# A change to a kernel

A Trainium2 kernel in raw Bass. Each change is traced through the code before it is run; then its result is given, and at the end why.

## The inputs

From the reference program:

~~~python
kernel_name = 'mk_lm_tower_d4_tok_ids256_r4_7a4506'
~~~

The reference program's inputs, by name, type and shape:

~~~text
x: int32 [64, 256]
itok_BS_0_255: int32 [64, 256]
itok_BS_0_511: int32 [64, 256]
itok_BS_0_127: int32 [64, 256]
itok_BS_0_63: int32 [64, 256]
itok_BS_0_3: int32 [64, 256]
L0_tok_E_et: float32 [64, 16]
L0_tok_E_fc: float32 [64, 16]
L0_tok_E_sc: float32 [128, 16]
L0_tok_E_of: float32 [128, 16]
L0_tok_E_tt: float32 [64, 16]
L0_tok_E_rc: float32 [4, 16]
L0_tok_W: float32 [64, 96]
L0_tok_b: float32 [64]
L0_tok_gamma: float32 [64]
L0_tok_beta: float32 [64]
L0_attn_Wq: float32 [64, 64]
L0_attn_Wk: float32 [64, 64]
L0_ffn_gamma: float32 [64]
L0_ffn_beta: float32 [64]
L0_ffn_Wr: float32 [64, 8]
L0_ffn_br: float32 [8]
L0_ffn_W1: float32 [8, 64, 128]
L0_ffn_b1: float32 [8, 128]
L0_ffn_W2: float32 [8, 128, 64]
L0_ffn_b2: float32 [8, 64]
L1_attn_w_qkv: float32 [64, 192]
L1_attn_b_qkv: float32 [192]
L1_attn_w_proj: float32 [64, 64]
L1_attn_b_proj: float32 [64]
L1_ffn_Wr: float32 [64, 8]
L1_ffn_br: float32 [8]
L1_ffn_W1: float32 [8, 64, 128]
L1_ffn_b1: float32 [8, 128]
L1_ffn_W2: float32 [8, 128, 64]
L1_ffn_b2: float32 [8, 64]
L1_ffn_gamma: float32 [64]
L1_ffn_beta: float32 [64]
L2_attn_WQ: float32 [64, 512]
L2_attn_WK: float32 [64, 512]
L2_attn_WV: float32 [64, 512]
L2_attn_Wout: float32 [512, 64]
L2_attn_bout: float32 [64]
L2_ffn_W_gat: float32 [64, 16]
L2_ffn_att_src: float32 [4, 4]
L2_ffn_att_dst: float32 [4, 4]
L2_ffn_b_gat: float32 [16]
L2_ffn_ln_gamma: float32 [16]
L2_ffn_ln_beta: float32 [16]
L2_ffn_W1: float32 [4, 64, 128]
L2_ffn_b1: float32 [4, 128]
L2_ffn_W2: float32 [4, 128, 64]
L2_ffn_b2: float32 [4, 64]
L2_ffn_edge_index: int32 [2, 262144]
L3_attn_w_qkv: float32 [64, 192]
L3_attn_w_proj: float32 [64, 64]
L3_attn_b_proj: float32 [64]
L3_attn_slopes: float32 [8]
L3_ffn_gate_w: float32 [64, 16]
L3_ffn_gate_b: float32 [16]
L3_ffn_w1: float32 [16, 64, 128]
L3_ffn_w2: float32 [16, 64, 128]
L3_ffn_w3: float32 [16, 128, 64]
~~~

## The kernel

This version passes the check below. Parts that the changes do not touch are left out, as marked.

~~~python
from contextlib import ExitStack
import concourse.bass as bass
from concourse import mybir
F32 = mybir.dt.float32
BF16 = mybir.dt.bfloat16
I32 = mybir.dt.int32
ACT = mybir.ActivationFunctionType
ALU = mybir.AluOpType
AX = mybir.AxisListType
ds = bass.ds
P = 128
D = 64
B, S = 64, 256
TOKENS = B * S
TILES = TOKENS // P
TPB = S // P
BIG = 1e30
def bc(ap, axis, n):
    shape = list(ap.shape)
    shape.insert(axis, n)
    return ap.unsqueeze(axis).broadcast_to(shape)
# ... lines 22 to 24 left out
def chain(eng, sem, i=0, per=0, base=0):
    n = [0]
    def link(ins):
        n[0] += 1
        ins.then_inc(sem, 1)
        eng.wait_ge(sem, base + i * per + n[0])
    link.count = n
    return link
# ... lines 33 to 39 left out
    def sb(self, name, shape, dt=F32):
        return self.ctx.enter_context(self.nc.sbuf_tensor(f"{self.name}_{name}", shape, dt))
    def ps(self, name, shape, dt=F32):
        return self.ctx.enter_context(self.nc.psum_tensor(f"{self.name}_{name}", shape, dt))
    def sem(self, name):
        s = self.nc.alloc_semaphore(f"{self.name}_{name}")
        self.sems.append(s)
        return s
# ... lines 48 to 55 left out
        made = st.sem("made")
        with nc.Block() as block:
            @block.vector
            def _(v):
                nc.vector.memset(g.XT[D:P, :], 0.0)
# ... lines 61 to 73 left out
def embed(nc, g, ids, tables, W, b):
# ... lines 75 to 78 left out
    NG = len(groups)
# ... lines 80 to 91 left out
        scale = st.sb("scale", [D, 1])
# ... lines 93 to 96 left out
        F, left = st.sb("F", [P, NG, D]), st.sb("left", [P, NG, D])
# ... lines 98 to 106 left out
        cleared, loaded, own = st.sem("cleared"), st.sem("loaded"), st.sem("vec_own")
# ... lines 108 to 117 left out
            def _(sp):
                sp.dma_start(w[:], W).then_inc(loaded, 16)
                sp.dma_start(bias[:], b.partition_broadcast(P)).then_inc(loaded, 16)
                sp.wait_ge(cleared, 1)
                for n, grp in enumerate(groups):
                    for m, k in enumerate(grp):
                        sp.dma_start(eg[64 * m:64 * m + V[k], n, EMB * k:EMB * (k + 1)], tables[k]).then_inc(loaded, 16)
# ... lines 125 to 146 left out
            def _(act):
                for k, t in enumerate(ids):
                    act.dma_start(ids32[k:k + 1, :], t.rearrange("b s -> (b s)").unsqueeze(0)).then_inc(ids_in, 16)
                for i in range(NI):
                    if i >= 2:
                        act.wait_ge(hot_full, 2 * (i - 1))
                    for k in range(2):
                        act.wait_ge(spread_full, 2 * i + k + 1)
                        nc.scalar.copy(spread[:, i % 2, 2 * k:2 * k + 2, :], spread_p[k][:]).then_inc(spread_moved, 1)
# ... lines 156 to 246 left out
def layernorm(nc, g, name, src, gamma=None, beta=None, keep=None, transposed=False, add=None, packed=False, doubled=False):
# ... lines 248 to 258 left out
        params, own = st.sem("params"), st.sem("vec_own")
# ... lines 260 to 266 left out
                def _(sp):
                    for c in range(2 * NI):
                        sp.wait_ge(evacuated, 4 + 2 * (c + 1))
                        s = slice(c * HT * P, (c + 1) * HT * P)
                        sp.dma_start(g.XT[D:P, s], g.XT[0:D, s]).then_inc(doubled_in, 16)
                    sp.wait_ge(doubled_in, 16 * 2 * NI)
            if gamma is not None:
                @block.sync
                def _(sp):
                    sp.dma_start(gam[:], gamma.partition_broadcast(P)).then_inc(params, 16)
                    sp.dma_start(bet[:], beta.partition_broadcast(P)).then_inc(params, 16)
# ... lines 278 to 359 left out
    made = st.sem("rev_made")
# ... lines 361 to 398 left out
        loaded, own, part_full = st.sem("loaded"), st.sem("vec_own"), st.sem("part_full")
# ... lines 400 to 407 left out
            def _(sp):
                sp.dma_start(w[0:D, :], Wr).then_inc(loaded, 16)
                sp.dma_start(w[D:P, :], Wr).then_inc(loaded, 16)
                sp.dma_start(bias[:], br.partition_broadcast(P)).then_inc(loaded, 16)
            @block.tensor
            def _(pe):
                pe.wait_ge(loaded, 48)
                for m in range(PAIRS):
                    for odd in range(2):
                        half = slice(D * odd, D * odd + D)
                        mm = nc.tensor.matmul(pl[:, odd, m, :], g.XT[half, m * P:(m + 1) * P], w[half, :], start=True, stop=True)
                    if (m + 1) % step == 0:
                        mm.then_inc(part_full, 1)
                gates.tensor(pe)
# ... lines 422 to 444 left out
            def _(pool):
                parts["pool"](pool)
                gates.gpsimd()
            @block.scalar
            def _(act):
                if probs:
                    act.wait_ge(shifted, 1)
                    nc.scalar.activation(L, L, ACT.Exp).then_inc(exped, 1)
                else:
                    parts["act"](act)
                gates.scalar(act)
# ... lines 456 to 491 left out
    made = st.sem("rev_made")
# ... lines 493 to 513 left out
def experts(nc, g, name, W1, W2, b1=None, b2=None, Wg=None, target=None):
    E, _, F = W1.shape
    U = 512
    NB = TOKENS // (2 * U)
# ... lines 518 to 520 left out
    halves = [slice(0, D), slice(D, P)]
# ... lines 522 to 537 left out
        loaded, cleared, picked, own = st.sem("loaded"), st.sem("cleared"), st.sem("picked"), st.sem("vec_own")
# ... lines 539 to 541 left out
        LOADS = 5 if gated else 10
# ... lines 543 to 667 left out
                def add(i):
                    v.wait_ge(y_turned, i + 1)
                    h = target[:, 8 * i:8 * i + 8, :].rearrange("p t d -> p (t d)")
                    nc.vector.tensor_tensor(h, h, yt[:], ALU.add).then_inc(y_added, 1)
# ... lines 672 to 687 left out
    def sb(name, shape, dt=F32):
        return ctx.enter_context(nc.sbuf_tensor(name, shape, dt))
    g.H = sb("H", [P, TILES, D])
    g.X = sb("X", [P, TILES, D])
    g.XT = sb("XT", [P, TOKENS])
    g.GT = sb("GT", [P, TOKENS], BF16)
    g.ident, g.ones = sb("ident", [P, P]), sb("ones", [P, P])
    g.identb = sb("identb", [P, P], BF16)
    g.eps, g.lane = sb("eps", [P, 1]), sb("lane", [P, 1])
# ... lines 697 to 703 left out
            def _(sp):
                for q in range(4):
                    t = slice(q * TILES // 4, (q + 1) * TILES // 4)
                    sp.dma_start(o[:, t, :], g.H[:, t, :]).then_inc(stored, 16)
                sp.wait_ge(stored, 64)
def attn0(nc, g, I):
    layernorm(nc, g, "ln_a0", g.H, keep=g.X, transposed=True)
    scale = D ** -0.5
# ... lines 712 to 715 left out
        prob = st.sb("prob", [P, 2, TPB, S])
# ... lines 717 to 728 left out
            def _(sp):
                sp.dma_start(wq[:], I["L0_attn_Wq"]).then_inc(loaded, 16)
                sp.dma_start(wk[:], I["L0_attn_Wk"]).then_inc(loaded, 16)
# ... lines 732 to 805 left out
def attn2(nc, g, I):
    layernorm(nc, g, "ln_ac", g.H, transposed=True, doubled=True)
    HEADS = 8
    HP = HEADS // 2
    NB = 4
    scale = float((D / HEADS) ** -0.5)
    halves = [slice(0, D), slice(D, P)]
    with Stage(nc, "attc") as st:
# ... lines 814 to 828 left out
        prob = spare[:, 4096:4096 + 2 * 2 * TPB * S].rearrange("p (k n a s) -> p k n a s", k=2, n=2, a=TPB)
# ... lines 830 to 846 left out
        with nc.Block() as block:
# ... lines 848 to 860 left out
            def _(pool):
                nc.gpsimd.memset(bout[:], 0.0).then_inc(pool_made, 1)
                pool.wait_ge(pool_made, 1)
                nc.gpsimd.tensor_copy(pair_sum[0:D, :], g.ident[0:D, 0:D]).then_inc(pool_made, 1)
                pool.wait_ge(pool_made, 2)
                nc.gpsimd.tensor_copy(pair_sum[D:P, :], g.ident[D:P, D:P]).then_inc(pool_made, 1)
            @block.tensor
            def _(pe):
# ... lines 869 to 903 left out
                def scores(b, hp):
# ... lines 905 to 931 left out
                def weigh(b, hp):
                    pe.wait_ge(probT_ready, 4 * b + hp + 1)
                    if hp == 0 and b:
                        pe.wait_ge(o_moved, b)
                    for j in range(TPB):
                        for n, half in enumerate(halves):
                            m = nc.tensor.matmul(op[half, 0:S], xB[:, b % NB, j, (2 * hp + n) * D:(2 * hp + n + 1) * D],
                                                 probT[:, hp % 2, n, j, :], start=hp + j == 0, stop=hp == HP - 1 and j == 1)
                    m.then_inc(pv_done, 1)
# ... lines 941 to 977 left out
            def _(act):
# ... lines 979 to 996 left out
                def turned_exps(b, hp):
# ... lines 998 to 1000 left out
                    nc.scalar.activation(probT[:, hp % 2].rearrange("p n j s -> p n (j s)"), sct[:], ACT.Exp,
                                         scale=scale).then_inc(probT_ready, 1)
# ... lines 1003 to 1059 left out
                def add(b):
                    v.wait_ge(o_turned, b + 1)
                    h = g.H[:, b * TPB:(b + 1) * TPB, :].rearrange("p a d -> p (a d)")
                    vec.tensor_tensor(h, h, ott, ALU.add).then_inc(h_added, 1)
# ... lines 1064 to 1083 left out
def narrow_attention(nc, g, name, w_qkv, w_proj, b_proj, b_qkv=None, slopes=None, neighbours=31):
    layernorm(nc, g, "ln_" + name, g.H, transposed=True)
    HEADS, DH = 8, D // 8
    linear = slopes is not None
    scale = DH ** -0.5
    def cols(u):
        return slice(u * P, (u + 1) * P) if linear else slice(u, S, 2)
    with Stage(nc, name) as st:
        wqk, wkv, wp = st.sb("wqk", [P, P]), st.sb("wkv", [P, P]), st.sb("wp", [P, D])
        bp = st.sb("bp", [P, D])
# ... lines 1094 to 1096 left out
        vs = st.sb("vs", [P, 2, 2, D])
# ... lines 1098 to 1100 left out
        oT = st.sb("oT", [P, 2, S])
# ... lines 1102 to 1108 left out
        if linear:
            vp = st.ps("vp", [P, 2, S // 2])
            stp = st.ps("stp", [D, D])[:]
            decay = st.sb("decay", [P, HEADS, P])
            dist = st.sb("dist", [P, P])
            nslope, nslope_p = st.sb("nslope", [P, HEADS]), st.sb("nslope_p", [P, 1])
            kdec, qdec_t = st.sb("kdec", [P, HEADS]), st.sb("qdec_t", [P, P])
            tmp8, mine, left = st.sb("tmp8", [P, HEADS]), st.sb("mine", [P, HEADS]), st.sb("left", [P, 1])
            pos = st.sb("pos", [P, P])
            Kd, state, qd = st.sb("Kd", [P, D]), st.sb("state", [P, D]), st.sb("qd", [P, 2, P])
        else:
            mask = st.sb("mask", [P, 4, P], BF16)
            maskf = st.sb("maskf", [P, P])
            prob = st.sb("prob", [P, 2, HEADS, P])
# ... lines 1123 to 1130 left out
        if linear:
            tabs, exped, state_full, state_ready, qd_ready, kd_ready = (
                st.sem(n) for n in ("tabs", "exped", "state_full", "state_ready", "qd_ready", "kd_ready"))
# ... lines 1134 to 1136 left out
        LOADS = 4 + (1 if linear else 3)
# ... lines 1138 to 1150 left out
        with nc.Block() as block:
# ... lines 1152 to 1169 left out
            def _(pool):
# ... lines 1171 to 1176 left out
                for t, pat, mul in ((headsf[:], [[-DH, HEADS], [1, D]], 0), (headsp[:], [[-DH, HEADS]], 1)):
                    then(nc.gpsimd.affine_select(out=t, in_=t, compare_op=ALU.is_ge, fill=0.0, base=0, pattern=pat,
                                                 channel_multiplier=mul))
                    then(nc.gpsimd.affine_select(out=t, in_=t, compare_op=ALU.is_ge, fill=0.0, base=DH - 1,
                                                 pattern=[[-a, c] for a, c in pat], channel_multiplier=-mul))
                if linear:
                    then(nc.gpsimd.iota(dist[:], pattern=[[1, P]], base=0, channel_multiplier=-1,
                                        allow_small_or_imprecise_dtypes=True))
                    then(nc.gpsimd.iota(pos[:], pattern=[[1, P]], base=0, channel_multiplier=0,
                                        allow_small_or_imprecise_dtypes=True))
                    pool.wait_ge(exped, HEADS)
                    nc.gpsimd.affine_select(out=decay[:], in_=decay[:], compare_op=ALU.is_ge, fill=0.0, base=0,
                                            pattern=[[0, HEADS], [1, P]], channel_multiplier=-1).then_inc(tabs, 1)
                else:
                    r, short = neighbours // 2, P - neighbours
                    lo, hi = maskf[:, 0:short], maskf[:, neighbours:P]
                    then(nc.gpsimd.affine_select(out=lo, in_=lo, compare_op=ALU.is_ge, fill=-BIG, base=r,
                                                 pattern=[[1, short]], channel_multiplier=-1))
                    then(nc.gpsimd.affine_select(out=hi, in_=hi, compare_op=ALU.is_ge, fill=-BIG, base=r - neighbours,
                                                 pattern=[[-1, short]], channel_multiplier=1))
# ... lines 1197 to 1207 left out
            def _(pe):
# ... lines 1209 to 1223 left out
                def scores(b, k, u):
# ... lines 1225 to 1249 left out
                def weigh(b, k, u):
# ... lines 1251 to 1266 left out
                def project(b, k):
                    pe.wait_ge(o_moved, 2 * b + 2 + 2)
                    for a in range(TPB):
                        m = nc.tensor.matmul(pp[:, a, :], oT[:, k, a * P:(a + 1) * P], wp[:], start=True, stop=True)
                    m.then_inc(proj_done, 1)
# ... lines 1272 to 1302 left out
            def _(act):
# ... lines 1304 to 1307 left out
                if linear:
                    act.wait_ge(tabs, 4)
                    for h in range(HEADS):
                        nc.scalar.activation(decay[:, h, :], dist[:], ACT.Exp, scale=nslope[:, h:h + 1]).then_inc(exped, 1)
                    nc.scalar.activation(kdec[:], tmp8[:], ACT.Exp).then_inc(exped, 1)
                    nc.scalar.activation(qdec_t[0:D], pos[0:D], ACT.Exp, scale=nslope_p[0:D]).then_inc(exped, 1)
# ... lines 1314 to 1316 left out
                def move_qk(b, k):
                    act.wait_ge(qkv_full, b + 1 + 2)
                    act.wait_ge(s_full, 2 * b + 2)
                    if linear:
                        nc.scalar.mul(q_s[0:D, k, :], qkp[0:D], scale).then_inc(qk_moved, 1)
                        nc.scalar.copy(kT[0:D, k, :], qkp[D:P]).then_inc(qk_moved, 1)
                    else:
                        nc.scalar.activation(q_s[0:D, k, :], qkp[0:D], ACT.Identity, bias=bq[:]).then_inc(qk_moved, 1)
                        nc.scalar.activation(kT[0:D, k, :], qkp[D:P], ACT.Identity, bias=bk[:]).then_inc(qk_moved, 1)
                def exps(b, u):
                    act.wait_ge(max_ready, 2 * b + u + 1)
                    act.wait_ge(turned, 2 * b + u + 1)
                    for h in range(HEADS):
                        m = nc.scalar.activation(prob[:, u, h, :], sp_[u][:, h, :], ACT.Exp, bias=nm[:, u, h:h + 1],
                                                 scale=scale, accum_out=rs[:, u, h:h + 1])
                    m.then_inc(s_read, 1)
                def move_weights(b, u):
                    act.wait_ge(pv_done, 2 * b + u + 3)
                    act.wait_ge(turned, 2 * b + u + 1 + 2)
                    nc.scalar.copy(weights[:, u], pt[:]).then_inc(w_ready, 1)
                def move_o(b, k, u):
                    act.wait_ge(proj_done, b + 1)
                    act.wait_ge(pv_done, 2 * b + u + 1 + 4)
                    nc.scalar.copy(oT[0:D, k, cols(u)], otp[:, u * P:(u + 1) * P]).then_inc(o_moved, 1)
# ... lines 1341 to 1362 left out
            def _(v):
                for t, value in zeroed + ones:
                    nc.vector.memset(t, value).then_inc(cleared, 1)
                v.wait_ge(cleared, NCLEAR)
                v.wait_ge(loaded, 16 * LOADS)
                v.wait_ge(built, NBUILT)
                v.sem_inc(s_full, 4)
# ... lines 1370 to 1373 left out
                if linear:
# ... lines 1375 to 1377 left out
                    link = chain(v, own)
                    nc.vector.tensor_scalar(nslope[:], nslope[:], -1.0, None, ALU.mult).then_inc(tabs, 1)
                    nc.vector.tensor_scalar(dist[:], dist[:], 0.0, None, ALU.max).then_inc(tabs, 1)
                    v.wait_ge(tabs, 2)
                    link(nc.vector.tensor_scalar(left[:], g.lane[:], -1.0, float(P), ALU.mult, ALU.add))
                    nc.vector.tensor_scalar(tmp8[:], nslope[:], left[:], None, ALU.mult).then_inc(tabs, 1)
                    link(nc.vector.tensor_tensor(mine[:], nslope[:], headsp[:], ALU.mult))
                    nc.vector.reduce_sum(nslope_p[:], mine[:], AX.X).then_inc(tabs, 1)
                    v.wait_ge(exped, HEADS + 2)
                    v.wait_ge(tabs, 5)
                else:
                    v.sem_inc(turned, 2)
                def maxima(b, u):
                    v.wait_ge(s_full, 2 * b + u + 1 + 4)
                    nc.vector.tensor_reduce(mx[:, u], sp_[u][:], AX.X, ALU.max).then_inc(maxed, 1)
                    v.wait_ge(maxed, 2 * b + u + 1)
                    nc.vector.tensor_scalar(nm[:, u], mx[:, u], -scale, None, ALU.mult).then_inc(max_ready, 1)
                def normalize(b, u):
# ... lines 1396 to 1398 left out
                    nc.vector.tensor_tensor(prob[:, u], prob[:, u], bc(rr[:, u], 2, P), ALU.mult).then_inc(normed, 1)
                def take_v(b, k):
                    v.wait_ge(qkv_full, b + 1 + 2)
                    if not linear:
                        v.wait_ge(qk_moved, 2 * b + 4)
                    v.wait_ge(vm_ready, 2 * b + 2)
                    for u in range(2):
                        if linear:
                            nc.vector.tensor_copy(vs[:, k, u, :], vp[:, u, D:2 * D]).then_inc(v_ready, 1)
                        else:
                            nc.vector.tensor_tensor(vs[:, k, u, :], vp[:, u, D:2 * D], bv[:], ALU.add).then_inc(v_ready, 1)
                    if linear:
                        if not (isinstance(b, int) and b == 0):
                            v.wait_ge(state_full, b)
                        nc.vector.tensor_tensor(Kd[:].rearrange("p (h d) -> p h d", h=HEADS),
                                                vp[:, 0, 0:D].rearrange("p (h d) -> p h d", h=HEADS),
                                                bc(kdec[:], 2, DH), ALU.mult).then_inc(kd_ready, 1)
                def mask_queries(b, k):
                    v.wait_ge(qk_moved, 2 * b + 2 + 2)
                    v.wait_ge(s_full, 2 * b + 2)
                    nc.vector.tensor_tensor(Qm[0:D, k], bc(q_s[0:D, k, :], 1, HEADS), bc(headsp[0:D], 2, S),
                                            ALU.mult).then_inc(qm_ready, 1)
                    if linear:
                        v.wait_ge(pv_done, 2 * b + 2)
                        nc.vector.tensor_tensor(qd[0:D, k, :], q_s[0:D, k, P:S], qdec_t[0:D], ALU.mult).then_inc(qd_ready, 1)
                def decayed(b, u):
                    v.wait_ge(s_full, 2 * b + u + 1 + 4)
                    v.wait_ge(pv_done, 2 * b + u + 3)
                    nc.vector.tensor_tensor(weights[:, u], sp_[u][:], decay[:], ALU.mult).then_inc(w_ready, 1)
                def take_state(b):
                    v.wait_ge(state_full, b + 1)
                    v.wait_ge(pv_done, 2 * b + 4)
                    nc.vector.tensor_tensor(state[0:D].rearrange("p (h d) -> p h d", h=HEADS),
                                            stp.rearrange("p (h d) -> p h d", h=HEADS), bc(headsp[0:D], 2, DH),
                                            ALU.mult).then_inc(state_ready, 1)
                def add(b):
                    v.wait_ge(proj_done, b + 1 + 2)
                    nc.vector.tensor_tensor(out[:], pp, bc(bp[:], 1, TPB), ALU.add).then_inc(added, 1)
                    v.wait_ge(added, b + 2)
                    h = g.H[:, ds(b * TPB, TPB), :]
                    nc.vector.tensor_tensor(h, h, out[:], ALU.add).then_inc(own, 1)
                def sequence(b, k, first=False, last=False):
                    if linear:
                        decayed(b, 0)
                        take_state(b)
                        decayed(b, 1)
                    else:
                        normalize(b, 0)
                        maxima(b, 1)
                    if not last:
                        take_v(b + 1, 1 - k)
                        mask_queries(b + 1, 1 - k)
                    if linear:
                        add(b)
                    else:
                        normalize(b, 1)
                        if not last:
                            maxima(b + 1, 0)
                        if not first:
                            add(b - 1)
                        if last:
                            v.wait_ge(own, B - 1)
                            add(b)
                take_v(0, 0)
                mask_queries(0, 0)
                if not linear:
                    maxima(0, 0)
                pipeline(v, sequence)
def attn1(nc, g, I):
# ... lines 1468 to 1475 stand in the diff
        w, bias = st.sb("w", [P, E]), st.sb("bias", [B, E])
        mean = st.sb("mean", [P, B])
        rw, load, hot, tmp, gt = (st.sb(n, [B, 1, E]) for n in ("rw", "load", "hot", "tmp", "gt"))
        mx, rs = st.sb("mx", [B, 1]), st.sb("rs", [B, 1])
        diag = st.sb("diag", [B, B, E])
        G = st.sb("G", [P, TILES, E])
        rest = st.sb("rest", [P, TILES, E])
        small = st.ps("small", [P, 2, E])
        spread = st.ps("spread", [P, B, E])
        loaded, own = st.sem("loaded"), st.sem("vec_own")
        mean_ready, product, probs_ready, diag_ready = (st.sem(n) for n in ("mean_ready", "product", "probs_ready", "diag_ready"))
        shifted, exped = st.sem("shifted"), st.sem("exped")
        gates = GateSplit(nc, g, st, E, rest[:])
        with nc.Block() as block:
            parts = {}
            @block.sync
            def _(sp):
                sp.dma_start(w[0:D, :], Wr).then_inc(loaded, 16)
                sp.dma_start(w[D:P, :], Wr).then_inc(loaded, 16)
                sp.dma_start(bias[:], br.partition_broadcast(B)).then_inc(loaded, 16)
            @block.tensor
            def _(pe):
                pe.wait_ge(loaded, 48)
                pe.wait_ge(mean_ready, 1)
                nc.tensor.matmul(small[0:B, 0, :], mean[:], w[:], start=True, stop=True).then_inc(product, 1)
                pe.wait_ge(probs_ready, 1)
                nc.tensor.matmul(small[0:B, 1, :], g.ones[0:B, 0:B], rw[:, 0, :], start=True, stop=True).then_inc(product, 1)
                pe.wait_ge(diag_ready, 1)
                nc.tensor.matmul(spread[:], g.ones[0:B, :], diag[:], start=True, stop=True).then_inc(product, 1)
                gates.tensor(pe)
            @block.vector
            def _(v):
                link = chain(v, own)
                def softmax(turn):
                    link(nc.vector.tensor_reduce(mx[:], rw[:], AX.XY, ALU.max))
                    nc.vector.tensor_scalar(rw[:], rw[:], mx[:], None, ALU.subtract).then_inc(shifted, 1)
                    v.wait_ge(exped, turn)
                    link(nc.vector.tensor_reduce(rs[:], rw[:], AX.XY, ALU.add))
                    link(nc.vector.reciprocal(rs[:], rs[:]))
                link(nc.vector.reduce_sum(mean[:], g.XT[:, 0:TOKENS // 2].rearrange("d (b q) -> d b q", q=P), AX.X))
                nc.vector.tensor_scalar(mean[:], mean[:], 1.0 / S, None, ALU.mult).then_inc(mean_ready, 1)
# ... lines 1517 to 1522 left out
                link(nc.vector.tensor_scalar(load[:, 0, :], small[0:B, 1, :], float(S), None, ALU.mult))
# ... lines 1524 to 1530 left out
                nc.vector.tensor_tensor(diag[:], bc(g.ident[0:B, 0:B], 2, E), bc(gt[:, 0, :], 1, B), ALU.mult).then_inc(diag_ready, 1)
                v.wait_ge(product, 3)
                link(nc.vector.tensor_copy(G[:].rearrange("p (b a) e -> p b a e", a=TPB), bc(spread[:], 2, TPB)))
                gates.vector(v, link, G[:])
            @block.gpsimd
            def _(pool):
                parts["pool"](pool)
                gates.gpsimd()
            @block.scalar
            def _(act):
                for turn in range(2):
                    act.wait_ge(shifted, turn + 1)
                    nc.scalar.activation(rw[:], rw[:], ACT.Exp).then_inc(exped, 1)
                parts["act"](act)
                gates.scalar(act)
def ffn1(nc, g, I):
    layernorm(nc, g, "ln_f1", g.H, keep=g.X, transposed=True, packed=True)
    route_sequences(nc, g, "routb", I["L1_ffn_Wr"], I["L1_ffn_br"], 8)
    experts(nc, g, "expb", I["L1_ffn_W1"], I["L1_ffn_W2"], I["L1_ffn_b1"], I["L1_ffn_b2"], target=g.X)
    layernorm(nc, g, "ln_out1", g.X, I["L1_ffn_gamma"], I["L1_ffn_beta"], add=g.H)
EDGES = 262144
ROW = EDGES // P
# ... lines 1553 to 1555 left out
def sort_edges(nc, g, keys, edges):
    NB = ROW // P
    ROW_BITS = ROW.bit_length() - 1
    LEVELS = EDGES.bit_length() - 1
    flat = g.X[:].rearrange("p t d -> p (t d)")
    with Stage(nc, "sort") as st:
# ... lines 1562 to 1575 left out
        T, back = st.ps("T", [P, NB, P]), st.ps("back", [P, NB, P])
        landed = flat[:, 3 * ROW:4 * ROW]
        loaded, own, ready, turned, flipped, copied = (
            st.sem(n) for n in ("loaded", "vec_own", "ready", "turned", "flipped", "copied"))
        def halves(buf, half):
            s = buf.rearrange("p (n two h) -> p n two h", two=2, h=half)
            return s[:, :, 0, :], s[:, :, 1, :]
        with nc.Block() as block:
            @block.sync
            def _(sp):
                rows = edges.rearrange("two (p f) -> two p f", p=P)
                sp.dma_start(bufs[0].bitcast(I32), rows[0]).then_inc(loaded, 16)
                sp.dma_start(dst[:], rows[1]).then_inc(loaded, 16)
            @block.scalar
            def _(act):
                for n, k in enumerate(range(ROW_BITS + 1, LEVELS + 1)):
                    act.wait_ge(ready, 2 * n + 1)
                    if n:
                        act.wait_ge(turned, 2 * n)
                    nc.scalar.activation(signed, current[n], ACT.Copy, scale=flip[:, k:k + 1]).then_inc(flipped, 1)
                    for part, (bank, half) in enumerate(((T, 1 << (k - ROW_BITS - 1)), (back, ROW // 2))):
                        act.wait_ge(turned, 2 * n + part + 1)
                        act.wait_ge(ready, 2 * n + part + 1)
                        nc.scalar.copy(halves(landed, half)[1], halves(bank[:].rearrange("p c q -> p (c q)"), half)[1]).then_inc(copied, 1)
            @block.tensor
            def _(pe):
                for n in range(LEVELS - ROW_BITS):
                    pe.wait_ge(flipped, n + 1)
                    for c in range(NB):
                        m = nc.tensor.transpose(T[:, c, :], signed[:, c * P:(c + 1) * P], g.ident[:])
                    m.then_inc(turned, 1)
                    pe.wait_ge(ready, 2 * n + 2)
                    for c in range(NB):
                        m = nc.tensor.transpose(back[:, c, :], across[n][:, c * P:(c + 1) * P], g.ident[:])
                    m.then_inc(turned, 1)
            @block.vector
            def _(v):
                link = chain(v, own)
                at = [0]
                def put():
                    at[0] ^= 1
                    return bufs[at[0]]
                def step(src, half, mirrored=False, done=None, second=None):
                    low, high = halves(put(), half)
                    a, b = halves(src, half)
                    if mirrored:
                        b = b[:, :, ::-1]
                    if second is not None:
                        b = halves(second, half)[1]
                    nc.vector.tensor_tensor(low, a, b, ALU.min)
                    last = nc.vector.tensor_tensor(high, a, b, ALU.max)
# ... lines 1627 to 1630 left out
                    return bufs[at[0]]
# ... lines 1632 to 1665 left out
ST = 2 * HEADS2 + CH
class Gat:
    def __init__(self, nc, g, ctx):
        def sb(name, shape, dt=F32):
            return ctx.enter_context(nc.sbuf_tensor("gat_" + name, shape, dt))
# ... lines 1671 to 1688 left out
def locate_runs(nc, g, q):
    COLS = 16
    SPREAD = (COLS, COLS // 2)
    with Stage(nc, "runs") as st:
        low, high = q.src_row, q.keep
        lane = st.sb("iota", [P, COLS, P], BF16)
# ... lines 1695 to 1702 left out
        own, made, values_ready, spread_ready, hot_ready, counted, passed, copied, summed, ends_ready, ends_out = (
# ... lines 1704 to 1706 left out
        with nc.Block() as block:
            @block.gpsimd
            def _(pool):
                nc.gpsimd.iota(lane[:], pattern=[[0, COLS], [1, P]], base=0, channel_multiplier=0,
                               allow_small_or_imprecise_dtypes=True).then_inc(made, 1)
                nc.gpsimd.memset(ones[:].bitcast(F32), 0.0).then_inc(made, 1)
                nc.gpsimd.memset(tri[:], 1.0).then_inc(made, 1)
                nc.gpsimd.iota(node[:], pattern=[[P, TILES]], base=0, channel_multiplier=1,
                               allow_small_or_imprecise_dtypes=True).then_inc(made, 1)
                pool.wait_ge(made, 4)
                nc.gpsimd.affine_select(out=tri[:], in_=tri[:], compare_op=ALU.is_gt, fill=0.0, base=0,
                                        pattern=[[1, P]], channel_multiplier=-1).then_inc(made, 1)
# ... lines 1719 to 1734 left out
            def _(act):
                act.wait_ge(values_ready, 1)
                with act.Fori(0, NI) as i:
                    for k in range(2):
                        act.wait_ge(hot_ready, 2 * i + k + 1)
                        for side, values in enumerate((low, high)):
                            n = SPREAD[side]
                            m = nc.scalar.copy(spread[:, k, side, :n], bc(values[:, ds((2 * i + k) * COLS, n)], 2, P))
                        m.then_inc(spread_ready, 1)
            @block.sync
            def _(sp):
                sp.wait_ge(ends_ready, 1)
                with nc.allow_non_contiguous_dma(reason="two columns, turned"):
                    sp.dma_start(q.t_edge_dst.rearrange("two p -> p two"), ends[:]).then_inc(ends_out, 16)
                sp.wait_ge(ends_out, 16)
# ... lines 1750 to 1801 left out
def node_logits(nc, g, q, W, att_src, att_dst):
    with Stage(nc, "nodes") as st:
# ... lines 1804 to 1811 left out
        own, loaded, cleared, full, tabled, out, zeroed, scattered, gathered, firsts_out = (
# ... lines 1813 to 1838 left out
            def _(pe):
                pe.wait_ge(loaded, 64)
                for t in range(TILES):
                    half, c = slice(D * (t % 2), D * (t % 2) + D), t // 2
                    m = nc.tensor.matmul(hp[:, t % 2, c, :], g.XT[half, c * P:(c + 1) * P], w[half, :], start=True, stop=True)
                m.then_inc(full, 1)
# ... lines 1845 to 1881 left out
class RunningSoftmax:
# ... lines 1883 to 1886 left out
        self.decay = st.sb("decay", [parts, C, HEADS2])
        self.addend = st.sb("addend", [parts, C, HEADS2 + CH])
    def maxima(self, v, link, out, before, e, keep):
        C = self.C
# ... lines 1891 to 1898 left out
    def sums(self, v, link, out, before, keep, values, weights=None):
        C = self.C
# ... lines 1901 to 1917 left out
def edge_softmax(nc, g, q):
    C = 64
    NI = ROW // (2 * C)
    with Stage(nc, "edges") as st:
# ... lines 1922 to 1927 left out
        state = g.GT[:].bitcast(F32)[:, 0:2 * C * ST].rearrange("p (k c r) -> p k c r", k=2, r=ST)
        soft = RunningSoftmax(st, P, C)
        own, idx_ready, rows_used, passed, diff_ready, exped, state_ready, starts_used = (
# ... lines 1931 to 1950 left out
            def _(pool):
                with pool.Fori(0, NI) as i:
                    for k in range(2):
                        pool.wait_ge(idx_ready, 2 * i + k + 1)
                        wait_apart(pool, rows_used, 2 * i + k + 1, passed)
                        for c in range(C):
                            nc.gpsimd.indirect_dma_start(
                                out=rows[:, k, c, :], out_offset=None, in_=q.t_table,
                                in_offset=bass.IndirectOffsetOnAxis(ap=idx[:, k, c:c + 1], axis=0)).then_inc(gathered[k], 16)
            @block.scalar
            def _(act):
                with act.Fori(0, NI) as i:
                    for k in range(2):
                        act.wait_ge(diff_ready, 2 * i + k + 1)
                        nc.scalar.activation(soft.diff[:], soft.diff[:], ACT.Exp).then_inc(exped, 1)
# ... lines 1966 to 2011 left out
def carry_states(nc, g, q):
    with Stage(nc, "carry") as st:
# ... lines 2014 to 2018 left out
        mine, prior = st.sb("mine", [P, 1], I32), st.sb("prior", [P, 1], I32)
# ... lines 2020 to 2024 left out
        loaded, moved, own, diff_ready, exped, done, first_in, weighed, merged_ready, stored = (
            st.sem(n) for n in ("loaded", "moved", "vec_own", "diff_ready", "exped", "done", "first_in",
                                "weighed", "merged_ready", "stored"))
        firsts_in, cleared, carried = (st.sem(n) for n in ("firsts_in", "cleared", "carried"))
        with nc.Block() as block:
# ... lines 2030 to 2042 left out
            def _(pool):
                at = bass.IndirectOffsetOnAxis(ap=q.first_end[:], axis=0)
                nc.gpsimd.indirect_dma_start(out=first[:], out_offset=None, in_=q.t_state, in_offset=at).then_inc(first_in, 16)
                pool.wait_ge(merged_ready, 1)
                pool.wait_ge(first_in, 16)
                nc.gpsimd.indirect_dma_start(out=q.t_state, out_offset=at, in_=merged[:], in_offset=None).then_inc(stored, 16)
                pool.wait_ge(stored, 16)
            @block.scalar
            def _(act):
                act.wait_ge(diff_ready, 1)
                nc.scalar.activation(soft.diff[:], soft.diff[:], ACT.Exp).then_inc(exped, 1)
                act.wait_ge(diff_ready, 2)
                nc.scalar.activation(weight[:], weight[:], ACT.Exp).then_inc(weighed, 1)
# ... lines 2056 to 2091 left out
def node_gates(nc, g, q, b_gat, gamma, beta):
    E = 4
    GROUPS = 4
    GT = TILES // GROUPS
# ... lines 2096 to 2105 left out
        own, loaded, diff_ready, exped, var_ready, std_ready = (
            st.sem(n) for n in ("vec_own", "loaded", "diff_ready", "exped", "var_ready", "std_ready"))
# ... lines 2108 to 2112 left out
            def _(sp):
                for n, t in enumerate((b_gat, gamma, beta)):
                    sp.dma_start(params[:, n, :], t.partition_broadcast(P)).then_inc(loaded, 16)
# ... lines 2116 to 2158 left out
            def _(act):
                for n in range(GROUPS):
                    act.wait_ge(diff_ready, n + 1)
                    nc.scalar.activation(diff[:, n], diff[:, n], ACT.Exp).then_inc(exped, 1)
                act.wait_ge(var_ready, 1)
                nc.scalar.activation(mean[:], mean[:], ACT.Sqrt, bias=g.eps[:], scale=1.0 / CH).then_inc(std_ready, 1)
                parts["act"](act)
                gates.scalar(act)
            @block.gpsimd
            def _(pool):
                for t in range(TILES):
                    nc.gpsimd.indirect_dma_start(
                        out=run[:, t, :], out_offset=None, in_=q.t_state,
                        in_offset=bass.IndirectOffsetOnAxis(ap=q.end_row[:, t:t + 1], axis=0)).then_inc(gathered[t // GT], 16)
                parts["pool"](pool)
                gates.gpsimd()
            @block.tensor
            def _(pe):
                gates.tensor(pe)
# ... lines 2178 to 2236 left out
~~~

## The check

Each version is built for the chip and then run in the instruction-level simulator with its race detector on. The run must end, and the outputs must be finite and agree with the reference within bounds. A version can fail by a data race, a semaphore race, a deadlock, NaN or inf, wrong values, a read of memory that it has not written, or a refusal by the build. The simulator fills memory that was never written with NaN and refuses most reads of bytes that still belong to an earlier tile.

## Change 1, to the kernel above

~~~diff
--- before.py
+++ after.py
@@ -1468,8 +1468,221 @@
     narrow_attention(nc, g, "attb", I["L1_attn_w_qkv"], I["L1_attn_w_proj"], I["L1_attn_b_proj"],
                      b_qkv=I["L1_attn_b_qkv"])
 def attn3(nc, g, I):
-    narrow_attention(nc, g, "attd", I["L3_attn_w_qkv"], I["L3_attn_w_proj"], I["L3_attn_b_proj"],
-                     slopes=I["L3_attn_slopes"])
+    layernorm(nc, g, "ln_attd", g.H, transposed=True, packed=True)
+    HEADS, DH = 8, 8
+    SETS, GROUPS, ROWS = 2, 4, 32
+    NB = 4
+    halves = [slice(0, D), slice(D, P)]
+    lanes = [slice(ROWS * c, ROWS * c + ROWS) for c in range(GROUPS)]
+    with Stage(nc, "attd") as st:
+        w = st.sb("w", [P, 3 * D])
+        wide = st.sb("wide", [P, 2, SETS, P])
+        wp, bp = st.sb("wp", [P, SETS, D]), st.sb("bp", [P, D])
+        nslope, mine = st.sb("nslope", [P, HEADS]), st.sb("mine", [P, SETS, GROUPS])
+        lane_is, nslope_p = st.sb("lane_is", [P, GROUPS]), st.sb("nslope_p", [P, SETS])
+        left, tmp8, kdec = st.sb("left", [P, 1]), st.sb("tmp8", [P, HEADS]), st.sb("kdec", [P, HEADS])
+        dist, pos = st.sb("dist", [P, P]), st.sb("pos", [P, P])
+        decay, qdec = st.sb("decay", [P, GROUPS, SETS, P]), st.sb("qdec", [P, SETS, P])
+        q, k = st.sb("q", [P, NB, SETS, S]), st.sb("k", [P, NB, SETS, S])
+        qd = st.sb("qd", [P, 2, SETS, P])
+        vs = st.sb("vs", [P, NB, TPB, D])
+        kd = st.sb("kd", [P, 2, SETS, GROUPS, ROWS])
+        state = st.sb("state", [P, 2, SETS, ROWS])
+        prob = st.sb("prob", [P, 2, GROUPS, TPB, SETS * P])
+        oT = st.sb("oT", [P, 2, TPB, SETS, P])
+        r1, r2 = st.ps("r1", [P, GROUPS, 512]), st.ps("r2", [P, GROUPS, 512])
+        scores_p = r2[:].rearrange("p c (a s j) -> p c a s j", a=TPB, s=SETS)
+        qk_p = r1[:, 0:2, :].rearrange("p a (w s j) -> p a w s j", w=2, s=SETS)
+        kv_p, v1_p = r1[:, 2, 0:2 * D], r1[:, 2, 2 * D:3 * D]
+        state_p = r1[:, 2, 3 * D:3 * D + SETS * ROWS].rearrange("p (s c) -> p s c", s=SETS)
+        add_p = r1[:, 2, S:S + TPB * D]
+        o_p = r1[:, 3, :].rearrange("p (a s j) -> p a s j", a=TPB, s=SETS)
+        names = ("loaded", "cleared", "made", "own", "ready", "tabs", "exped", "decay_ready", "biased", "qk_full", "qk_moved",
+                 "misc_full", "misc_read", "s_full", "decayed", "qd_ready", "o_full", "o_moved")
+        (loaded, cleared, made, own, ready, tabs, exped, decay_ready, biased, qk_full, qk_moved,
+         misc_full, misc_read, s_full, decayed, qd_ready, o_full, o_moved) = (st.sem(n) for n in names)
+        LOADS = 16 * 4 + 16 * HEADS
+        with nc.Block() as block:
+            @block.sync
+            def _(sp):
+                for half in halves:
+                    sp.dma_start(w[half, :], I["L3_attn_w_qkv"]).then_inc(loaded, 16)
+                sp.dma_start(nslope[:], I["L3_attn_slopes"].partition_broadcast(P)).then_inc(loaded, 16)
+                sp.dma_start(bp[:], I["L3_attn_b_proj"].partition_broadcast(P)).then_inc(loaded, 16)
+                sp.wait_ge(cleared, 1)
+                for s in range(SETS):
+                    for c in range(GROUPS):
+                        h, at = GROUPS * s + c, (ROWS + DH) * c
+                        sp.dma_start(wp[at:at + DH, s, :], I["L3_attn_w_proj"][h * DH:(h + 1) * DH, :]).then_inc(loaded, 16)
+            @block.gpsimd
+            def _(pool):
+                nc.gpsimd.iota(dist[:], pattern=[[1, P]], base=0, channel_multiplier=-1,
+                               allow_small_or_imprecise_dtypes=True).then_inc(made, 1)
+                nc.gpsimd.iota(pos[:], pattern=[[1, P]], base=0, channel_multiplier=0,
+                               allow_small_or_imprecise_dtypes=True).then_inc(made, 1)
+                nc.gpsimd.memset(kd[:], 0.0).then_inc(made, 1)
+                pool.wait_ge(exped, 1)
+                nc.gpsimd.affine_select(out=decay[:], in_=decay[:], compare_op=ALU.is_ge, fill=0.0, base=0,
+                                        pattern=[[0, GROUPS], [0, SETS], [1, P]], channel_multiplier=-1).then_inc(decay_ready, 1)
+                pool.wait_ge(loaded, LOADS)
+                for c in range(8):
+                    h = g.H[:, 16 * c:16 * c + 16, :]
+                    nc.gpsimd.tensor_tensor(h, h, bc(bp[:], 1, 16), ALU.add).then_inc(biased, 1)
+            @block.tensor
+            def _(pe):
+                pe.wait_ge(loaded, LOADS)
+                pe.wait_ge(ready, 1)
+                def half_x(b, a):
+                    return g.XT[halves[a], b * P:(b + 1) * P]
+                def project(b):
+                    for which in range(2):
+                        for s in range(SETS):
+                            for a in range(TPB):
+                                m = nc.tensor.matmul(qk_p[:, a, which, s, :], wide[halves[a], which, s, :], half_x(b, a),
+                                                     start=True, stop=True)
+                    m.then_inc(qk_full, 1)
+                def keys_values(b):
+                    nc.tensor.matmul(kv_p, half_x(b, 0), w[halves[0], D:3 * D], start=True, stop=True)
+                def later_values(b):
+                    return nc.tensor.matmul(v1_p, half_x(b, 1), w[halves[1], 2 * D:3 * D], start=True, stop=True)
+                def make_state(b):
+                    for s in range(SETS):
+                        m = nc.tensor.matmul(state_p[:, s, :], kd[:, b % 2, s].rearrange("p c r -> p (c r)"),
+                                             vs[:, b % NB, 0, s * ROWS:(s + 1) * ROWS], start=True, stop=True)
+                    return m
+                def project_out(b):
+                    pe.wait_ge(o_moved, b + 1)
+                    for a in range(TPB):
+                        for s in range(SETS):
+                            m = nc.tensor.matmul(add_p[:, a * D:(a + 1) * D], oT[:, b % 2, a, s, :], wp[:, s, :],
+                                                 start=s == 0, stop=s == SETS - 1)
+                    return m
+                def scores(b):
+                    pe.wait_ge(qk_moved, b + 1)
+                    if b:
+                        pe.wait_ge(decayed, b)
+                    for a in range(TPB):
+                        for s in range(SETS):
+                            for c, lane in enumerate(lanes):
+                                m = nc.tensor.matmul(scores_p[:, c, a, s, :], k[lane, b % NB, s, a * P:(a + 1) * P],
+                                                     q[lane, b % NB, s, a * P:(a + 1) * P], start=True, stop=True)
+                    m.then_inc(s_full, 1)
+                def weigh(b):
+                    pe.wait_ge(decayed, b + 1)
+                    pe.wait_ge(qd_ready, b + 1)
+                    if b:
+                        pe.wait_ge(o_moved, b)
+                    for s in range(SETS):
+                        for c, lane in enumerate(lanes):
+                            nc.tensor.matmul(o_p[lane, 1, s, :], state[lane, b % 2, s, :], qd[lane, b % 2, s, :], start=True, stop=False)
+                    for a in range(TPB):
+                        for s in range(SETS):
+                            for c, lane in enumerate(lanes):
+                                m = nc.tensor.matmul(o_p[lane, a, s, :], vs[:, b % NB, a, s * ROWS:(s + 1) * ROWS],
+                                                     prob[:, b % 2, c, a, s * P:(s + 1) * P], start=a == 0, stop=True)
+                    m.then_inc(o_full, 1)
+                for i in range(-1, B + 3):
+                    if 0 <= i < B:
+                        scores(i)
+                    if i >= 0:
+                        pe.wait_ge(misc_read, i + 1)
+                    if i + 1 < B:
+                        project(i + 1)
+                        keys_values(i + 1)
+                        m = later_values(i + 1)
+                    if 0 <= i < B:
+                        m = make_state(i)
+                    if 0 <= i - 2 < B:
+                        m = project_out(i - 2)
+                    if i <= B + 1:
+                        m.then_inc(misc_full, 1)
+                    if 0 <= i - 1 < B:
+                        weigh(i - 1)
+            @block.scalar
+            def _(act):
+                def move_queries_keys(b):
+                    act.wait_ge(qk_full, b + 1)
+                    for which, to in enumerate((q, k)):
+                        m = nc.scalar.copy(to[:, b % NB].rearrange("p s (a j) -> p a s j", a=TPB), qk_p[:, :, which])
+                    m.then_inc(qk_moved, 1)
+                def move_out(b):
+                    act.wait_ge(o_full, b + 1)
+                    if b >= 2:
+                        act.wait_ge(misc_full, b + 2)
+                    nc.scalar.copy(oT[:, b % 2], o_p).then_inc(o_moved, 1)
+                act.wait_ge(made, 3)
+                act.wait_ge(tabs, 4)
+                for h in range(HEADS):
+                    m = nc.scalar.activation(decay[:, h % GROUPS, h // GROUPS, :], dist[:], ACT.Exp, scale=nslope[:, h:h + 1])
+                m.then_inc(exped, 1)
+                nc.scalar.activation(kdec[:], tmp8[:], ACT.Exp).then_inc(exped, 1)
+                for s in range(SETS):
+                    m = nc.scalar.activation(qdec[:, s, :], pos[:], ACT.Exp, scale=nslope_p[:, s:s + 1])
+                m.then_inc(exped, 1)
+                for i in range(-1, B + 1):
+                    if i + 1 < B:
+                        move_queries_keys(i + 1)
+                    if 0 <= i - 1:
+                        move_out(i - 1)
+            @block.vector
+            def _(v):
+                vec = nc.vector
+                link = chain(v, own)
+                vec.memset(wp[:], 0.0).then_inc(cleared, 1)
+                link(vec.memset(wide[:], 0.0))
+                v.wait_ge(loaded, LOADS)
+                for which in range(2):
+                    to = wide[:, which].rearrange("p s (c r) -> p (s c) r", r=ROWS)[:, :, 0:DH]
+                    m = vec.tensor_scalar(to, w[:, which * D:(which + 1) * D].rearrange("p (h r) -> p h r", r=DH),
+                                          1.0 if which else DH ** -0.5, None, ALU.mult)
+                m.then_inc(ready, 1)
+                vec.tensor_scalar(nslope[:], nslope[:], -1.0, None, ALU.mult).then_inc(tabs, 1)
+                v.wait_ge(made, 3)
+                vec.tensor_scalar(dist[:], dist[:], 0.0, None, ALU.max).then_inc(tabs, 1)
+                v.wait_ge(tabs, 2)
+                link(vec.tensor_scalar(left[:], g.lane[:], -1.0, float(P), ALU.mult, ALU.add))
+                vec.tensor_scalar(tmp8[:], nslope[:], left[:], None, ALU.mult).then_inc(tabs, 1)
+                link(vec.reduce_sum(lane_is[:], g.ident[:].rearrange("p (c r) -> p c r", r=ROWS), AX.X))
+                link(vec.tensor_tensor(mine[:], nslope[:].rearrange("p (s c) -> p s c", s=SETS), bc(lane_is[:], 1, SETS), ALU.mult))
+                vec.reduce_sum(nslope_p[:], mine[:], AX.X).then_inc(tabs, 1)
+                v.wait_ge(exped, 3)
+                def decays(b):
+                    v.wait_ge(s_full, b + 1)
+                    if b == 0:
+                        v.wait_ge(decay_ready, 1)
+                    if b >= 2:
+                        v.wait_ge(o_full, b - 1)
+                    vec.tensor_tensor(prob[:, b % 2], r2[:].rearrange("p c (a n) -> p c a n", a=TPB),
+                                      bc(decay[:].rearrange("p c s j -> p c (s j)"), 2, TPB), ALU.mult).then_inc(decayed, 1)
+                def move_keys_values(b):
+                    vec.tensor_tensor(kd[:, b % 2].rearrange("p s c r -> p (s c) r")[:, :, 0:DH],
+                                      kv_p[:, 0:D].rearrange("p (h r) -> p h r", r=DH), bc(kdec[:], 2, DH), ALU.mult)
+                    vec.tensor_copy(vs[:, b % NB, 0, :], kv_p[:, D:2 * D])
+                    return vec.tensor_copy(vs[:, b % NB, 1, :], v1_p)
+                def move_state(b):
+                    return vec.tensor_copy(state[:, b % 2], state_p)
+                def add(b):
+                    if b % 8 == 0:
+                        v.wait_ge(biased, b // 8 + 1)
+                    h = g.H[:, b * TPB:(b + 1) * TPB, :].rearrange("p a d -> p (a d)")
+                    return vec.tensor_tensor(h, h, add_p, ALU.add)
+                def decay_queries(b):
+                    v.wait_ge(qk_moved, b + 1)
+                    vec.tensor_tensor(qd[:, b % 2], q[:, b % NB, :, P:S], qdec[:], ALU.mult).then_inc(qd_ready, 1)
+                for i in range(-1, B + 2):
+                    if 0 <= i < B:
+                        decays(i)
+                    v.wait_ge(misc_full, i + 2)
+                    if i + 1 < B:
+                        m = move_keys_values(i + 1)
+                    if 0 <= i < B:
+                        m = move_state(i)
+                    if 0 <= i - 2 < B:
+                        m = add(i - 2)
+                    m.then_inc(misc_read, 1)
+                    if i + 1 < B:
+                        decay_queries(i + 1)
+                v.wait_ge(misc_read, B + 3)
 def route_sequences(nc, g, name, Wr, br, E):
     capacity = float(-(-TOKENS * 5 // (4 * E)))
     with Stage(nc, name) as st:
~~~

### Trace

1. Hunk by hunk. There is one hunk: `attn3` no longer calls `narrow_attention` and gets its own stage "attd".
 - New SBUF tensors run from `w` to `oT`, all F32 by the default of `st.sb`.
 - PSUM: `r1` and `r2`, each [P, 4, 512] F32, so four banks each.
 - Eighteen semaphores, and programs for sync, gpsimd, tensor, scalar and vector.
 - `r1` banks 0 and 1 hold `qk_p`; bank 2 holds `kv_p`, `v1_p`, `state_p` and `add_p`; bank 3 holds `o_p`. `r2` holds the scores, bank c for lane c.

2. Head layout. `wide` places head 4s+c at columns 32c to 32c+7 of set s. `weigh` writes 32 value columns (four heads) into lane c, so head c's own values sit at partition 32c+8c = 40c. `at = (ROWS + DH) * c` gives 0, 40, 80, 120, and the other rows of `wp` are zero from `vec.memset(wp[:], 0.0)`, which the loads wait for with `sp.wait_ge(cleared, 1)`. The layout agrees.

3. Tables. `decay` uses max(j-i, 0), then `affine_select` keeps j-i >= 0. Across chunks, `kdec` uses 128-i and `qdec` uses j, which sum to 128+j-i. `exped` reaches 1 on the last of the eight decay activations, and the pool waits for it. `mine` is [P,2,4] and reduces to `nslope_p` [P,2]. These are right.

4. Does the PSUM fit? `r1` and `r2` take 8 KiB each, 16 KiB per partition in all, which is the whole PSUM and no more.

5. Does the SBUF fit? Per partition, the tower's tensors live for the whole program: `g.H` 128·64·4 = 32768, `g.X` 32768, `g.XT` 16384·4 = 65536, `g.GT` 16384·2 = 32768. That is 163840. `ident` and `ones` add 1024, `identb` 256, `eps` and `lane` 8, giving 165128.

6. The new stage in bytes:
 - `w` 768, `wide` 2048, `wp` 512, `bp` 256: 3584.
 - `dist` and `pos` 1024, `decay` 4096, `qdec` 1024: 9728 so far.
 - `q` and `k`, 4·2·256·4 = 8192 each: 26112.
 - `qd`, `vs`, `kd`, 2048 each: 32256. `state` 512: 32768.
 - `prob`, 2·4·2·256·4 = 16384: 49152. `oT`, 2·2·2·128·4 = 4096: 53248.
 - `nslope`, `mine`, `lane_is`, `nslope_p`, `left`, `tmp8`, `kdec`: 32+32+16+8+4+32+32 = 156, giving 53404.

 The sum is 165128 + 53404 = 218532 bytes. The Trainium skill's SBUF page gives 224 KiB active and about 208 KiB usable once the 16 KiB descriptor scratch is taken: 212992. The stage is 5540 bytes over. The layernorm's own stage comes before and is not counted. Lines 697 to 703 are left out and could only add. Nothing in the new stage is carved from `g.X` or `g.GT`, whereas `attn2` takes its `prob` from `spare`. On the printed lines the allocation does not fit.

7. Loop counts, in case it builds. PE's trip i increments `misc_full` to i+2, through trip B+1, which makes B+3 = 67; vector's trips -1 to B+1 wait i+2 and increment `misc_read` to 67. PE's trip B+2 waits `misc_read` 67. Scores(0) waits `qk_moved` 1, which the scalar engine gives after project(0) in trip -1. At i = 1, weigh(0) raises `o_full` to 1, the scalar engine's trip 1 moves it, and project_out(0) in trip 2 waits `o_moved` 1. No cycle appears.

8. Slots of `state`, `vs`, `kd`, `prob`, `oT`. `state` slot i%2 is written in vector trip i after `misc_full` i+2; its last reader, weigh(i-2), is in PE trip i-1, issued before that increment, and matmuls complete in order. `prob` waits `o_full` b-1. `oT` waits `misc_full` b+2, which covers project_out(b-2). All are ordered.

9. The slot of `qd`: does `decay_queries(i + 1)` wait for weigh(i-1)? Take i = 1. Vector waits `s_full` 2, `misc_full` 3 and `qk_moved` 3, then writes `qd[:, 0]` for b = 2. PE trip 1 increments `misc_full` to 3 on make_state(1), and only afterwards issues weigh(0), which reads `qd[lane, 0, ...]`. `qk_moved` 3 follows project(2), also ahead of weigh(0). The `o_full` wait in `decays` is skipped at b = 1, and at b = 2 covers only weigh(0). Nothing orders that write after that read: a data race on `qd`, repeated each middle trip.

10. Accumulation in `o_p`. The state matmuls write `o_p[lane, 1, s, :]` with `start=True, stop=False`. The a = 0 matmuls then use `start=a == 0`, also true, in the same bank 3 and the same quadrant. The Trainium skill's PSUM page says such a first matmul clears the written bits of the whole bank on that quadrant. The a = 1 matmuls, with start false, then find the bits clear and overwrite, so the state term is lost for queries 128 to 255. On a chip these are wrong values, finite.

11. Bank 2 takes `kv_p` from rows 0 to 63 and `v1_p` from rows 64 to 127 back to back: different row tiles, one bank and the same quadrants, which the same page names as a collision risk. `project` puts each half in its own bank, and `scores` gives each lane its own, so only this pair is exposed.

12. Weighing. Three independent faults stand beside the pair of step 11: the stage is 5540 bytes beyond the usable SBUF, `qd` is overwritten without order, and the accumulation of the second chunk loses its state term. The space fault is met first, when the tensors are allocated at build. If the builder's limit were looser than the page's figure, the pair of step 11 would come next, in PE's trip -1, ahead of the unordered `qd` access and of the comparison of values. The forecast is a refusal by the build for lack of SBUF.

Verdict before the run: the build refuses it (chance of passing: 5 in 100).

### Result

The version was refused by the build.

~~~text
AssertionError: ran out of SBUF while allocating tensor attd_prob (dt.float32[128, 2, 4, 2, 256]); need 16384B, have 14656B (base=214688, top=229344)
  line 2424, in tower: forward(nc, allocate(nc, ctx), I, out)
  line 2417, in forward: attn3(nc, g, I)
  line 1491, in attn3: prob = st.sb("prob", [P, 2, GROUPS, TPB, SETS * P])
  line 41, in sb: return self.ctx.enter_context(self.nc.sbuf_tensor(f"{self.name}_{name}", shape, dt))
~~~

## Trying a fix

Step 6 found this: `attd_prob` needs 16384 bytes and 14656 remain, and `oT` still needs 4096. `packed=True` leaves columns 8192 onwards of `g.XT` unread here, so `prob` can live there. Steps 9, 10 and 11 name the hidden faults, mended too.

~~~diff
--- before.py
+++ after.py
@@ -1478,4 +1478,5 @@
         w = st.sb("w", [P, 3 * D])
         wide = st.sb("wide", [P, 2, SETS, P])
+        wkv = st.sb("wkv", [P, 3 * D])
         wp, bp = st.sb("wp", [P, SETS, D]), st.sb("bp", [P, D])
         nslope, mine = st.sb("nslope", [P, HEADS]), st.sb("mine", [P, SETS, GROUPS])
@@ -1489,5 +1490,6 @@
         kd = st.sb("kd", [P, 2, SETS, GROUPS, ROWS])
         state = st.sb("state", [P, 2, SETS, ROWS])
-        prob = st.sb("prob", [P, 2, GROUPS, TPB, SETS * P])
+        prob = g.XT[:, TOKENS // 2:TOKENS // 2 + 2 * GROUPS * TPB * SETS * P].rearrange(
+            "p (k c a n) -> p k c a n", k=2, c=GROUPS, a=TPB)
         oT = st.sb("oT", [P, 2, TPB, SETS, P])
         r1, r2 = st.ps("r1", [P, GROUPS, 512]), st.ps("r2", [P, GROUPS, 512])
@@ -1543,7 +1545,5 @@
                     m.then_inc(qk_full, 1)
                 def keys_values(b):
-                    nc.tensor.matmul(kv_p, half_x(b, 0), w[halves[0], D:3 * D], start=True, stop=True)
-                def later_values(b):
-                    return nc.tensor.matmul(v1_p, half_x(b, 1), w[halves[1], 2 * D:3 * D], start=True, stop=True)
+                    return nc.tensor.matmul(r1[:, 2, 0:3 * D], g.XT[:, b * P:(b + 1) * P], wkv[:], start=True, stop=True)
                 def make_state(b):
                     for s in range(SETS):
@@ -1575,8 +1575,8 @@
                     for s in range(SETS):
                         for c, lane in enumerate(lanes):
-                            nc.tensor.matmul(o_p[lane, 1, s, :], state[lane, b % 2, s, :], qd[lane, b % 2, s, :], start=True, stop=False)
-                    for a in range(TPB):
-                        for s in range(SETS):
-                            for c, lane in enumerate(lanes):
+                            for a in range(TPB):
+                                if a == 1:
+                                    nc.tensor.matmul(o_p[lane, 1, s, :], state[lane, b % 2, s, :], qd[lane, b % 2, s, :],
+                                                     start=True, stop=False)
                                 m = nc.tensor.matmul(o_p[lane, a, s, :], vs[:, b % NB, a, s * ROWS:(s + 1) * ROWS],
                                                      prob[:, b % 2, c, a, s * P:(s + 1) * P], start=a == 0, stop=True)
@@ -1589,6 +1589,5 @@
                     if i + 1 < B:
                         project(i + 1)
-                        keys_values(i + 1)
-                        m = later_values(i + 1)
+                        m = keys_values(i + 1)
                     if 0 <= i < B:
                         m = make_state(i)
@@ -1631,4 +1630,5 @@
                 vec.memset(wp[:], 0.0).then_inc(cleared, 1)
                 link(vec.memset(wide[:], 0.0))
+                link(vec.memset(wkv[:], 0.0))
                 v.wait_ge(loaded, LOADS)
                 for which in range(2):
@@ -1636,5 +1636,6 @@
                     m = vec.tensor_scalar(to, w[:, which * D:(which + 1) * D].rearrange("p (h r) -> p h r", r=DH),
                                           1.0 if which else DH ** -0.5, None, ALU.mult)
-                m.then_inc(ready, 1)
+                vec.tensor_copy(wkv[0:D, 0:2 * D], w[0:D, D:3 * D])
+                vec.tensor_copy(wkv[D:P, 2 * D:3 * D], w[D:P, 2 * D:3 * D]).then_inc(ready, 1)
                 vec.tensor_scalar(nslope[:], nslope[:], -1.0, None, ALU.mult).then_inc(tabs, 1)
                 v.wait_ge(made, 3)
@@ -1669,4 +1670,6 @@
                 def decay_queries(b):
                     v.wait_ge(qk_moved, b + 1)
+                    if b >= 2:
+                        v.wait_ge(o_full, b - 1)
                     vec.tensor_tensor(qd[:, b % 2], q[:, b % NB, :, P:S], qdec[:], ALU.mult).then_inc(qd_ready, 1)
                 for i in range(-1, B + 2):
~~~

After the move, `oT` and the new 768-byte `wkv` take 4864 of the 14656 bytes left. The `o_full` wait orders `qd` behind its reader without a cycle, since weigh(b-2) needs only earlier vector work. Each state product is now added to before another start clears its bits, and bank 2 takes full-row matmuls alone. The risks are later use of `g.XT` and matmuls based at partition 96; passing is likelier than not. Chance of passing: 72 in 100.

The patched version passed the check.

The run confirms that the build accepts the allocation and that the check passes; the patched version was not run on a chip. The view of `g.XT` cures the shortage. Whether a later stage reads columns 8192 onwards before it writes them stands in left-out lines, so on that point only the passing run speaks for the view. The other hunks were not tested alone. With two `qd` slots, `decay_queries(i + 1)` now waits for weigh(i-1), giving up that overlap. 9792 bytes stay free, enough for 2048 bytes of further slots.

## Why change 1 failed

The rule is capacity: the Trainium skill's SBUF page gives 224 KiB per partition, less the descriptor scratch, and tensors that live for the whole program count in every stage. Before the change `attn3` called `narrow_attention` with slopes, and that function's printed `prob` stands only in the branch without them, so this stage did not pay for it.

On a chip. The build refuses this version, so no program exists and nothing reaches a chip.

The trace in hindsight. The forecast was right, and step 6 decided it. Its 5540 counts printed tensors only; the message, with `oT` added, gives 5824. The 284 between are 252 B more below the base, likely in part rounding, and a top 32 B under 224 KiB. Step 6 also flagged the left-out tower lines.

The build stopped first, so the faults of steps 9 to 11 did not show in a run. By the code, step 9's unordered `qd` write stands; the patched version makes `decay_queries` wait for `o_full`. Step 10's lost state term follows from the PSUM page; the start of the s = 1 state matmul also clears the bits of the s = 0 one. In the patched version each state matmul comes just before its own a = 1 matmul. Step 11's pair became one matmul with `wkv`. Its "only this pair" holds by quadrant: the state matmuls of `weigh` also put four row tiles into bank 3, each in its own quadrant.

To carry over. When a change adds buffers to a stage, add the bytes per partition of all the stage's buffers to those of all other tensors that live during it and to the 16 KiB scratch, and hold the sum against 224 KiB.
